# A change to a kernel

A Trainium2 kernel in raw Bass. Each change is traced through the code before it is run; then its result is given, and at the end why.

## The inputs

From the reference program:

~~~python
kernel_name = 'mk_xattn_seq_d2_seqx_r8_94ce6d'
~~~

The reference program's inputs, by name, type and shape:

~~~text
x: float32 [4, 256, 256]
ctx_2048: float32 [4, 256, 256]
mask_BxS2_bf1: bool [4, 256]
L0_xattn_Wq: float32 [256, 256]
L0_xattn_Wk: float32 [256, 256]
L0_xattn_Wv: float32 [256, 256]
L0_xattn_Wo: float32 [256, 256]
L0_xattn_ln_gamma: float32 [256]
L0_xattn_ln_beta: float32 [256]
L0_xattn_gate: float32 [1]
L1_xattn_ln1_scale: float32 [256]
L1_xattn_ln1_offset: float32 [256]
L1_xattn_wq1: float32 [256, 2048]
L1_xattn_bq1: float32 [2048]
L1_xattn_wk1: float32 [256, 2048]
L1_xattn_bk1: float32 [2048]
L1_xattn_wv1: float32 [256, 2048]
L1_xattn_bv1: float32 [2048]
L1_xattn_wo1: float32 [2048, 256]
L1_xattn_bo1: float32 [256]
L1_xattn_bias_k1: float32 [1, 1, 16, 128]
L1_xattn_bias_v1: float32 [1, 1, 16, 128]
L1_xattn_ln2_scale: float32 [256]
L1_xattn_ln2_offset: float32 [256]
L1_xattn_wq2: float32 [256, 2048]
L1_xattn_bq2: float32 [2048]
L1_xattn_wk2: float32 [256, 2048]
L1_xattn_bk2: float32 [2048]
L1_xattn_wv2: float32 [256, 2048]
L1_xattn_bv2: float32 [2048]
L1_xattn_wo2: float32 [2048, 256]
L1_xattn_bo2: float32 [256]
L1_xattn_bias_k2: float32 [1, 1, 16, 128]
L1_xattn_bias_v2: float32 [1, 1, 16, 128]
L1_xattn_ln_mlp_scale: float32 [256]
L1_xattn_ln_mlp_offset: float32 [256]
L1_xattn_w_fc1: float32 [256, 1024]
L1_xattn_b_fc1: float32 [1024]
L1_xattn_w_fc2: float32 [1024, 256]
L1_xattn_b_fc2: float32 [256]
~~~

## The kernel

This version passes the check below. Parts that the changes do not touch are left out, as marked.

~~~python
from contextlib import ExitStack
import numpy as np
import concourse.bass as bass
from concourse import mybir
from concourse.alu_op_type import AluOpType as ALU
ACT = mybir.ActivationFunctionType
F32 = mybir.dt.float32
F32R = mybir.dt.float32r
U8 = mybir.dt.uint8
AX_X = mybir.AxisListType.X
P = 128
BATCH, SEQ, HID = 4, 256, 256
KT = HID // P
ROWS = BATCH * SEQ
RT = ROWS // P
HEADS = 16
EPS = 1e-5
HD0 = HID // HEADS
HG0 = 4
NG0 = HEADS // HG0
SCALE0 = float(HD0) ** -0.5
LAYERS = 2
HD = 128
GH = 2
GROUPS = HEADS // GH
GW = GH * HD
SCALE = float(HD) ** -0.5
TOK = SEQ + 1
KW = SEQ + 2
BWR = HEADS + 2
STEPS = 16
BODIES = HEADS * BATCH // STEPS
WO_LAG = 6
TAIL = 3
T_LAG0, PV_LAG0 = 3, 5
TAIL0 = 7
FF = 1024
FT = FF // P
C_V, C_Q, C_K, C_SMALL, C_O, C_BV, C_END = 0, 512, 1024, 1536, 1542, 2054, 2054 + 2 * GH * BWR
C_LN, C_GATE, C_B1, C_MASK, C_COLS = 0, 16, 17, 25, 29
C0_Q, C0_K, C0_V, C0_O, C0_END = 0, 1024, 2048, 2560, 3584
def first_body(j):
    return isinstance(j, int) and j == 0
def build_program(nc, x_rows, x_t, ctx_rows, ctx_t, mask_rows, cols, ident_in, w0, wg, bo18, w2, b2, out):
    with ExitStack() as ctx:
        def sb(name, shape, dt=F32, on=ctx):
            return on.enter_context(nc.sbuf_tensor(name, shape, dt))
        def sem(name):
            return ctx.enter_context(nc.semaphore(name))
        bank = [ctx.enter_context(nc.psum_tensor(f"bank{i}", [P, 512], F32)) for i in range(8)]
        prm = sb("prm", [P, C_COLS])
        ident = sb("ident", [P, P])
        x = sb("x", [P, RT, HID])
        ctxH, ctxL = sb("ctxH", [P, KT, ROWS], F32R), sb("ctxL", [P, KT, ROWS], F32R)
        hH, hL = sb("hH", [P, KT, ROWS], F32R), sb("hL", [P, KT, ROWS], F32R)
        ln_st = sb("ln_st", [P, RT, 6])
        ln_mv = sb("ln_mv", [P, RT, 2])
        ln_sd = sb("ln_sd", [P, RT])
# ... lines 59 to 117 left out
        d_wa, d_wo, d_bo, d_w2, d_b2, d_out, d_w0q, d_xt2 = [
            sem(n) for n in ("d_wa", "d_wo", "d_bo", "d_w2", "d_b2", "d_out", "d_w0q", "d_xt2")]
        ln_stat, ln_agg, ln_sqrt, ln_rcp, ln_xn, ln_tr, ln_y_done, ln_hi, ln_lo = [
            sem(n) for n in ("ln_stat", "ln_agg", "ln_sqrt", "ln_rcp", "ln_xn", "ln_tr", "ln_y_done", "ln_hi", "ln_lo")]
        sp_hi, sp_lo, c_hi, c_lo = sem("sp_hi"), sem("sp_lo"), sem("c_hi"), sem("c_lo")
        mask_s, mask_ready, v0p_zero = sem("mask_s"), sem("mask_ready"), sem("v0p_zero")
# ... lines 124 to 127 left out
        g_qm, g_s, g_max, g_exp, g_rs, g_norm = [
            sem(n) for n in ("g_qm", "g_s", "g_max", "g_exp", "g_rs", "g_norm")]
        g_t, g_pth, g_ptl, g_pv, g_ah, g_al, g_wo, g_add = [
            sem(n) for n in ("g_t", "g_pth", "g_ptl", "g_pv", "g_ah", "g_al", "g_wo", "g_add")]
        w_hi_b = sem("w_hi_b")
        w_hi, w_v, w_q, w_k, w_o, bv_d = sem("w_hi"), sem("w_v"), sem("w_q"), sem("w_k"), sem("w_o"), sem("bv_d")
# ... lines 134 to 144 left out
        def three_passes(pe, dst, lhs, rhs, first, last):
            pe.matmul(dst, lhs[0], rhs[0], start=first, stop=False)
            pe.matmul(dst, lhs[0], rhs[1], start=False, stop=False)
            return pe.matmul(dst, lhs[1], rhs[0], start=False, stop=last)
        SPLITS = [("xt", 0), ("xt", ROWS), ("w0", C0_Q), ("w0", C0_Q + 512), ("xt", 512), ("xt", ROWS + 512)]
        def split_aps(what, c):
            if what == "xt":
                kt, r = divmod(c, ROWS)
                return xt_raw[:, c:c + 512], hH[:, kt, r:r + 512], hL[:, kt, r:r + 512]
            return w0raw[:, c:c + 512], w0H[:, c:c + 512], w0L[:, c:c + 512]
        def projected(i):
            return bank[4 + i % 4 if i < 8 else (4 + i) % 8]
        def v0_part(b, t, g):
            return v0[:, bass.ds(b * 2 + t, 1), g * HG0 * HD0:(g + 1) * HG0 * HD0].rearrange(
                "p t (j d) -> p (t j) d", j=HG0)
        def v0p_part(t, g, lo):
            v = v0p[t][:, g * HG0:(g + 1) * HG0, :]
            return bass.AP(tensor=v.tensor, offset=v.offset + lo * HD0,
                           ap=[list(v.ap[0]), [P + 2 * HD0, HG0], [1, HD0]])
        def step(k):
            return (k // 8) % 2, (k // 4) % 2, (k // 2) % 2, k % 2
        def projects_q(k, first):
            return k % 2 == (1 if first and k < 2 else 0)
        def outputs_at(k, first, last):
            if last and k >= 14:
                return {14: (8,), 15: (9, 10), 16: (11,), 17: (12, 13), 18: (14, 15)}.get(k, ())
            return () if first and k < WO_LAG else (k - WO_LAG,)
        def value_bank(j, m):
            return bank[2] if first_body(j) and m in (1, 3) else bank[6]
        def gated_outputs_at(k, first):
            if k >= HEADS:
                return {17: (0, 1), 18: (2, 3), 19: (4, 5), 22: (6, 7)}.get(k, ())
            return (k - 5,) if 5 <= k < 13 and not first else ()
        def output_bank(m, last):
            return bank[4] if last and m >= 8 and m % 2 == 1 else bank[7]
        block = ctx.enter_context(nc.Block())
        @block.sync
        def _(sp):
            halves = [(xt_raw[:, :].rearrange("p (k r) -> p k r", k=KT)[:, :, h * 512:h * 512 + 512],
                       x_t.rearrange("p (k r) -> p k r", k=KT)[:, :, h * 512:h * 512 + 512]) for h in range(2)]
            sp.dma_start(*halves[0]).then_inc(d_xt, 16)
            sp.dma_start(w0raw[:, C0_Q:C0_K], w0[:, C0_Q:C0_K]).then_inc(d_w0q, 16)
            sp.dma_start(*halves[1]).then_inc(d_xt2, 16)
            sp.dma_start(mask8[:, :], mask_rows).then_inc(d_mask, 16)
            sp.dma_start(prm[:, :], cols).then_inc(d_prm, 16)
            sp.dma_start(ident[:, :], ident_in).then_inc(d_ident, 16)
            sp.dma_start(c_rows[:, :, :], ctx_rows.rearrange("(r p) c -> p r c", p=P)).then_inc(d_crows, 16)
            sp.dma_start(w0raw[:, C0_K:C0_END], w0[:, C0_K:C0_END]).then_inc(d_w0, 16)
            sp.dma_start(ct_raw[:, :], ctx_t).then_inc(d_ct, 16)
            sp.dma_start(x[:, :, :], x_rows.rearrange("(r p) c -> p r c", p=P)).then_inc(d_x, 16)
            sp.dma_start(stage[:, 0:C_O], wg[0, :, 0:C_O]).then_inc(d_wa, 16)
            sp.dma_start(stage[:, C_O:C_END], wg[0, :, C_O:C_END]).then_inc(d_wo, 16)
            sp.wait_ge(g_add, 2 * BATCH)
            sp.dma_start(bo[:, :, :], bo18).then_inc(d_bo, 16)
            sp.dma_start(w2raw[:, :], w2).then_inc(d_w2, 16)
            sp.dma_start(b2b[:, :], b2).then_inc(d_b2, 16)
            with sp.Fori(1, LAYERS * GROUPS + 1) as n:
                sp.wait_ge(w_k, n)
                sp.dma_start(stage[:, 0:C_O], wg[n, :, 0:C_O]).then_inc(d_wa, 16)
                sp.wait_ge(w_o, n)
                sp.dma_start(stage[:, C_O:C_END], wg[n, :, C_O:C_END]).then_inc(d_wo, 16)
            for r in range(RT):
                sp.wait_ge(f2_add, r + 1)
                sp.dma_start(out[r * P:(r + 1) * P, :], res[:, r, :]).then_inc(d_out, 16)
            sp.wait_ge(d_out, 16 * RT)
        @block.tensor
        def _(pe):
            def ln_transposes(n, half):
                pe.wait_ge(ln_xn, n * RT + 4 * half + 4)
                for kt in range(KT):
                    for i in range(4):
                        mm = pe.transpose(bank[2 * half + kt][:, i * P:(i + 1) * P], xn[:, 4 * half + i, kt * P:(kt + 1) * P],
                                          ident[:, :])
                    mm.then_inc(ln_tr, 1)
            def proj_bank(i):
                if 4 <= i < 12:
                    pe.wait_ge(pj_lo, i - 3)
                elif 12 <= i < 16:
                    pe.wait_ge(ln_y_done, i - 11)
                elif i >= 16:
                    pe.wait_ge(pj_lo, i - 7)
                return projected(i)
            def project(i, c0, inH, inL):
                half, g = divmod(i % 8, NG0)
                dst = proj_bank(i)
                for kt in range(KT):
                    c = c0 + kt * 512 + g * P
                    r = slice(half * 512, half * 512 + 512)
                    mm = three_passes(pe, dst[:, :], (w0H[:, c:c + P], w0L[:, c:c + P]),
                                      (inH[:, kt, r], inL[:, kt, r]), kt == 0, kt == KT - 1)
                mm.then_inc(pj_mm, 1)
# ... lines 236 to 258 left out
            pe.wait_ge(pj_lo, 16)
            pe.wait_ge(v0_cp, 6)
            def gated_batch(b, first=False, last=False):
                for k in range(HEADS + (TAIL0 if last else 0)):
                    if k < HEADS:
                        pe.wait_ge(g_qm, b * HEADS + k + 1)
                        if not (first and k < 2):
                            pe.wait_ge(g_max, b * HEADS + k - 1)
                        for qt in range(2):
                            lhs = q0m[:, k % 4, qt * P:(qt + 1) * P]
                            dst = bank[k % 2][:, qt * SEQ:(qt + 1) * SEQ]
                            pe.matmul(dst, lhs, k0H[:, k // HG0, bass.ds(b * SEQ, SEQ)], start=True, stop=False)
                            mm = pe.matmul(dst, lhs, k0L[:, k // HG0, bass.ds(b * SEQ, SEQ)], start=False, stop=True)
                        mm.then_inc(g_s, 1)
                    for c in gated_outputs_at(k, first):
                        g, qt = divmod(c, 2)
                        before = NG0 if k < HEADS else 0
                        pe.wait_ge(g_al, b * NG0 - before + g + 1)
                        q = slice(qt * P, (qt + 1) * P)
                        w = C0_O + g * HID
                        mm = three_passes(pe, bank[6 + qt][:, 0:HID], (a0H[:, g, q], a0L[:, g, q]),
                                          (w0H[:, w:w + HID], w0L[:, w:w + HID]), g == 0, g == NG0 - 1)
                        if g == NG0 - 1:
                            mm.then_inc(g_wo, 1)
                    m = k - PV_LAG0
                    if (m >= 0 or not first) and m < HEADS:
                        n, head = b * HEADS + m, m % HEADS
                        g = head // HG0
                        if head % HG0 == 0:
                            pe.wait_ge(vp_lo, b * NG0 + m // HG0 + 1)
                            if not (first and m < 2 * HG0):
                                pe.wait_ge(g_al, b * NG0 + m // HG0 - 1)
                        pe.wait_ge(g_ptl, n + 1)
                        for tt in range(2):
                            for i, src in enumerate((pt0H, pt0L)):
                                mm = pe.matmul(bank[4 + g % 2][:, 0:SEQ], v0p[tt][:, head, :],
                                               src[:, head % 2, tt * SEQ:(tt + 1) * SEQ],
                                               start=(head % HG0 == 0 and tt == 0 and i == 0),
                                               stop=(head % HG0 == HG0 - 1 and tt == 1 and i == 1))
                        mm.then_inc(g_pv, 1)
                    m = k - T_LAG0
                    if (m >= 0 or not first) and m < HEADS:
                        n = b * HEADS + m
                        pe.wait_ge(g_norm, n + 1)
                        if first and m < 2:
                            pe.wait_ge(v0_cp, 8)
                        else:
                            pe.wait_ge(g_ptl, n - 1)
                        for tt in range(2):
                            for qt in range(2):
                                mm = pe.transpose(bank[2 + m % 2][:, tt * SEQ + qt * P:tt * SEQ + (qt + 1) * P],
                                                  p0[:, m % 4, qt, tt * P:(tt + 1) * P], ident[:, :])
                        mm.then_inc(g_t, 1)
            gated_batch(0, first=True)
            with pe.Fori(1, BATCH - 1) as b:
                gated_batch(b)
            gated_batch(BATCH - 1, last=True)
            pe.wait_ge(g_add, 2 * BATCH)
            def weights(part, slot, c, n):
                o = {"v": 0, "q": 512, "k": 1024, "o": 1536}[part] + c
                return wH[slot][:, o:o + n], wL[slot][:, o:o + n]
            def project_v(L, j, m):
                slot, bp = (m // 8) % 2, (m // 4) % 2
                if m % 8 == 0:
                    pe.wait_ge(w_v, L * GROUPS + j * 2 + m // 8 + 1)
                if not (first_body(j) and m < 2):
                    before = 1 if first_body(j) and m < 5 else 0
                    pe.wait_ge(v_lo, L * 64 + j * STEPS + m - before)
                r = slice((bp * 4 + m % 4) * P, (bp * 4 + m % 4 + 1) * P)
                for kt in range(KT):
                    mm = three_passes(pe, value_bank(j, m)[:, 0:GW], (ctxH[:, kt, r], ctxL[:, kt, r]),
                                      weights("v", slot, kt * GW, GW), kt == 0, kt == KT - 1)
                mm.then_inc(v_mm, 1)
            def project_qk(L, j, u, is_q):
                slot, bp, h = (u // 4) % 2, (u // 2) % 2, u % 2
                ready, free, done, to = (w_q, q_lo, q_mm, 4) if is_q else (w_k, k_lo, k_mm, 5)
                if is_q and u == 2 and first_body(j):
                    pe.wait_ge(ln_lo, (L + 1) * 4 + 4)
                if u % 4 == 0:
                    pe.wait_ge(ready, L * GROUPS + j * 2 + u // 4 + 1)
                if not (first_body(j) and u == 0):
                    pe.wait_ge(free, L * 32 + j * 8 + u)
                inH, inL = (hH, hL) if is_q else (ctxH, ctxL)
                r = slice(bp * 512, bp * 512 + 512)
                for kt in range(KT):
                    if is_q and u == 0 and first_body(j):
                        pe.wait_ge(ln_lo, (L + 1) * 4 + kt + 1)
                    mm = three_passes(pe, bank[to][:, :], weights("q" if is_q else "k", slot, kt * GW + h * HD, HD),
                                      (inH[:, kt, r], inL[:, kt, r]), kt == 0, kt == KT - 1)
                mm.then_inc(done, 1)
            def scores(L, j, k):
                slot = (k // 2) % 2
                if k % 2 == 0:
                    pe.wait_ge(q_lo, L * 32 + j * 8 + k // 2 + 1)
                    pe.wait_ge(k_lo, L * 32 + j * 8 + k // 2 + 1)
                    pe.wait_ge(kb_cp, L * 32 + j * 8 + k // 2 + 1)
                if not (first_body(j) and k == 0):
                    pe.wait_ge(s_exp, L * 64 + j * STEPS + k)
                b = k % 2
# ... lines 358 to 362 left out
            def values(L, j, k):
# ... lines 364 to 366 left out
                pe.wait_ge(v_lo, L * 64 + j * STEPS + k // 4 * 4 + b * 2 + 2)
                if first_body(j) and k == 0:
                    pe.wait_ge(ln_y_done, (L + 1) * 4 + 4)
                else:
# ... lines 371 to 377 left out
            def transposes(L, j, k):
                pe.wait_ge(s_norm, L * 64 + j * STEPS + k + 1)
                if first_body(j) and k == 0:
                    pe.wait_ge(ln_y_done, (L + 1) * 4 + 3)
                else:
                    pe.wait_ge(pt_lo, L * 64 + j * STEPS + k)
                for tt in range(2):
                    for qt in range(2):
                        mm = pe.transpose(bank[2][:, tt * SEQ + qt * P:tt * SEQ + (qt + 1) * P],
                                          pr[:, k % 2, qt, tt * P:(tt + 1) * P], ident[:, :])
                mm.then_inc(t_mm, 1)
            def output(L, j, m, last):
# ... lines 390 to 393 left out
                if last and m >= 8:
                    pe.wait_ge(x_add, L * 64 + j * STEPS + (m - 1 if m >= 10 else 8))
                elif not (first_body(j) and m == 0):
                    pe.wait_ge(x_add, L * 64 + j * STEPS + m)
                k = m + WO_LAG
                if k < STEPS and k % 8 == 0 or (first_body(j) and m == 0):
                    pe.wait_ge(bw_add, L * GROUPS + j * 2 + k // 8 + 1)
                dst, bias = output_bank(m, last)[:, 0:HID], last and m >= 8
                if bias:
                    rt = m - 8
                    pe.wait_ge(pbt_cp, L * 2 + rt // 4 + 1)
                    pe.matmul(dst, pbT[:, rt * P:(rt + 1) * P], bw[:, :], start=True, stop=False)
                pe.wait_ge(a_lo, L * 64 + j * STEPS + m // 4 * 4 + 3 + b)
                for h in range(GH):
# ... lines 408 to 411 left out
            def bias_product(L, j, g):
                pe.wait_ge(w_o, L * GROUPS + j * 2 + g + 1)
                if not (first_body(j) and g == 0):
                    pe.wait_ge(x_add, L * 64 + j * STEPS + 8 * g - WO_LAG)
                for h in range(GH):
                    c = slice(h * BWR, (h + 1) * BWR)
                    mm = three_passes(pe, bank[7][0:BWR, 0:HID], (bvH[:, g, c], bvL[:, g, c]),
                                      weights("o", g, h * HID, HID), h == 0, h == GH - 1)
                mm.then_inc(bw_mm, 1)
            def bias_token(L, half):
                pe.wait_ge(s_pb, L * 64 + 60 + 4 * half)
                pe.wait_ge(v_lo, L * 64 + 64)
                if half == 1:
                    pe.wait_ge(pbt_cp, L * 2 + 1)
                for i in range(4):
                    mm = pe.transpose(bank[6][0:BWR, i * P:(i + 1) * P], pb[:, 4 * half + i, :], ident[:, :])
                mm.then_inc(pbt_mm, 1)
# ... lines 429 to 491 left out
        def _(act):
            def load_table(func):
                act.activation(unread[:, :], prm[:, C_MASK:C_MASK + 1], func)
            def ln_sqrts(n, half):
                act.wait_ge(ln_agg, n * 4 + 2 * half + 2)
                h = slice(4 * half, 4 * half + 4)
                act.activation(ln_sd[:, h], ln_sd[:, h], ACT.Sqrt).then_inc(ln_sqrt, 1)
            def ln_his(n, half, kts=range(KT)):
                for kt in kts:
                    u = 2 * half + kt
                    act.wait_ge(ln_tr, n * 4 + u + 1)
                    if not (first_body(n) and half == 0):
                        act.wait_ge(ln_lo, n * 4 + u - 1)
                    act.nop(nofuse=True)
                    c = C_LN + n * 4 + kt
                    act.activation(ln_y[:, kt, :], bank[2 * half + kt][:, :], ACT.Identity, bias=prm[:, bass.ds(c + 2, 1)],
                                   scale=prm[:, bass.ds(c, 1)]).then_inc(ln_y_done, 1)
                    act.wait_ge(ln_y_done, n * 4 + u + 1)
                    dst = (anH if first_body(n) else hH)[:, kt, half * 512:half * 512 + 512]
                    act.activation(dst, ln_y[:, kt, :], ACT.Copy).then_inc(ln_hi, 1)
            def split_his(parts):
                for what, c in parts:
                    src, hi, _ = split_aps(what, c)
                    act.activation(hi, src, ACT.Copy).then_inc(sp_hi, 1)
            def project_hi(i):
                act.wait_ge(pj_mm, i + 1)
                half, g = divmod(i % 8, NG0)
                dst = (q0 if i < 8 else k0H)[:, g, half * 512:half * 512 + 512]
                act.activation(dst.bitcast(F32R), projected(i)[:, :], ACT.Copy).then_inc(pj_hi, 1)
# ... lines 521 to 539 left out
            for i in range(8, 16):
                project_hi(i)
            act.activation(prm[:, C_GATE:C_GATE + 1], prm[:, C_GATE:C_GATE + 1], ACT.Tanh).then_inc(gate_t, 1)
            def spread_v_hi(b, g):
                for t in range(2):
                    a = act.activation(v0p_part(t, g, 0), v0_part(b, t, g), ACT.Copy)
                a.then_inc(vp_hi, 1)
# ... lines 547 to 555 left out
            def gated_batch(b, first=False, last=False):
                for k in range(HEADS + (TAIL0 if last else 0)):
                    m = k - T_LAG0
                    if (m >= 0 or not first) and m < HEADS:
                        n = b * HEADS + m
                        act.wait_ge(g_t, n + 1)
                        if not (first and m < 2):
                            act.wait_ge(g_pv, n - 1)
                        act.activation(pt0H[:, m % 2, :], bank[2 + m % 2][:, :], ACT.Copy).then_inc(g_pth, 1)
                    if k < HEADS:
                        n = b * HEADS + k
                        act.wait_ge(g_max, n + 1)
                        if not (first and k < 4):
                            act.wait_ge(g_t, n - 3)
                        for qt in range(2):
                            e = act.activation(p0[:, k % 4, qt, :], s0[:, k % 2, qt, :], ACT.Exp,
                                               bias=nb[:, k % 4, qt:qt + 1], scale=-1.0,
                                               accum_out=sm[:, k % 4, qt:qt + 1])
                        e.then_inc(g_exp, 1)
                    m = k - PV_LAG0
                    if (m >= 0 or not first) and m < HEADS and m % HG0 == HG0 - 1:
                        g = m // HG0
                        act.wait_ge(g_pv, b * HEADS + m + 1)
                        act.activation(a0H[:, g % NG0, :], bank[4 + g % 2][:, 0:SEQ], ACT.Copy).then_inc(g_ah, 1)
                    if last and k == 17:
                        ln_sqrts(1, 0)
                    if k % HG0 == 0 and k < HEADS and not (last and k == 12):
                        g = k // HG0 + 1
                        if not (first and g < NG0):
                            act.wait_ge(g_pv, b * HEADS + 4 * (g - NG0) + 4)
                        spread_v_hi(b + g // NG0, g % NG0)
            gated_batch(0, first=True)
            with act.Fori(1, BATCH - 1) as b:
                gated_batch(b)
            gated_batch(BATCH - 1, last=True)
            def body(L, j, first=False, last=False):
                for k in range(STEPS + (TAIL if last else 0)):
                    if k < STEPS:
                        act.wait_ge(s_nb, L * 64 + j * STEPS + k + 1)
                        if not (first_body(j) and k < 2):
                            act.wait_ge(t_mm, L * 64 + j * STEPS + k - 1)
                            act.wait_ge(s_pb, L * 64 + j * STEPS + k - 1)
                        for qt in range(2):
                            e = act.activation(pr[:, k % 2, qt, :], bank[qt][:, 0:TOK], ACT.Exp,
                                               bias=nb[:, k % 2, qt:qt + 1], scale=SCALE,
# ... lines 601 to 628 left out
            def project_v_hi(L, j, m):
                act.wait_ge(v_mm, L * 64 + j * STEPS + m + 1)
                act.activation(vH[:, (m // 4) % 2, m % 4, :], value_bank(j, m)[:, 0:GW], ACT.Copy).then_inc(v_hi, 1)
            def project_qk_hi(L, j, u, is_q):
                g, h = (u // 4) % 2, u % 2
                if is_q:
                    act.wait_ge(q_mm, L * 32 + j * 8 + u + 1)
                    act.activation(qH[:, u % 2, :], bank[4][:, :], ACT.Identity,
                                   bias=small[:, g, h:h + 1]).then_inc(q_hi, 1)
                else:
                    act.wait_ge(k_mm, L * 32 + j * 8 + u + 1)
                    act.activation(kH[:, u % 2, :, 0:SEQ], bank[5][:, :].rearrange("p (b t) -> p b t", b=2),
                                   ACT.Identity, bias=small[:, g, 2 + h:3 + h]).then_inc(k_hi, 1)
# ... lines 642 to 651 left out
                body(L, 0, first=True)
                with act.Fori(1, BODIES - 1) as j:
                    body(L, j)
                body(L, BODIES - 1, last=True)
            ln_his(LAYERS + 1, 0)
            ln_sqrts(LAYERS + 1, 1)
            for i in range(2 * FT):
                if i == 4:
                    ln_his(LAYERS + 1, 1)
                f = i % FT
                act.wait_ge(f1_mm, i + 1)
                if i >= 2:
                    act.wait_ge(f1_lo, i - 1)
                act.activation(gel[:, i % 2, :], bank[4 + i % 2][:, :], ACT.Gelu,
                               bias=prm[:, C_B1 + f:C_B1 + f + 1]).then_inc(f1_gelu, 1)
        @block.vector
        def _(dve):
            def ln_stats(n, r, src):
                st = ln_st[:, r, :] if isinstance(r, int) else ln_st[:, r, :].rearrange("p r s -> p (r s)")
                dve.bn_stats(st, src).then_inc(ln_stat, 1)
            def ln_vars(n, half):
                h = slice(4 * half, 4 * half + 4)
                dve.wait_ge(ln_stat, n * RT + 4 * half + 4)
                dve.nop(nofuse=True)
                for r in range(4 * half, 4 * half + 4):
                    ag = dve.bn_aggr(ln_mv[:, r, :], ln_st[:, r, :])
                ag.then_inc(ln_agg, 1)
                dve.wait_ge(ln_agg, n * 4 + 2 * half + 1)
                dve.tensor_scalar(ln_sd[:, h], ln_mv[:, h, 1], EPS, None, ALU.add).then_inc(ln_agg, 1)
            def ln_norms(n, half, src):
                h = slice(4 * half, 4 * half + 4)
                dve.wait_ge(ln_sqrt, n * 2 + half + 1)
                dve.reciprocal(ln_rs[:, h], ln_sd[:, h]).then_inc(ln_rcp, 1)
                dve.wait_ge(ln_rcp, n * 2 + half + 1)
                for r in range(4 * half, 4 * half + 4):
                    dve.tensor_scalar(xn[:, r, :], src[:, r, :], ln_mv[:, r, 0:1], ln_rs[:, r:r + 1],
                                      ALU.subtract, ALU.mult).then_inc(ln_xn, 1)
            def ln_los(n, half, kts=range(KT)):
                H, Lo = (anH, anL) if first_body(n) else (hH, hL)
                for kt in kts:
                    dve.wait_ge(ln_hi, n * 4 + 2 * half + kt + 1)
                    r = slice(half * 512, half * 512 + 512)
                    dve.tensor_tensor(Lo[:, kt, r], ln_y[:, kt, :], as_f32(H[:, kt, r]),
                                      ALU.subtract).then_inc(ln_lo, 1)
            def split_los(parts, n0):
                for n, (what, c) in enumerate(parts):
                    src, hi, lo = split_aps(what, c)
                    dve.wait_ge(sp_hi, n0 + n + 1)
                    dve.tensor_tensor(lo, src, as_f32(hi), ALU.subtract).then_inc(sp_lo, 1)
            def project_lo(i):
                half, g = divmod(i % 8, NG0)
                r = slice(half * 512, half * 512 + 512)
                dve.wait_ge(pj_hi, i + 1)
                if i < 8:
                    dve.tensor_tensor(q0[64:P, g, r], projected(i)[64:P, :], q0[64:P, g, r],
                                      ALU.subtract).then_inc(pj_lo, 1)
                else:
                    dve.tensor_tensor(k0L[:, g, r], projected(i)[:, :], as_f32(k0H[:, g, r]),
                                      ALU.subtract).then_inc(pj_lo, 1)
# ... lines 711 to 713 left out
            for r in range(RT):
                ln_stats(0, r, c_rows[:, r, :])
                if r == 3:
                    ln_vars(0, 0)
# ... lines 718 to 730 left out
            project_lo(9)
            dve.wait_ge(d_mask, 16)
            dve.tensor_copy(maskb[:, :], mask8[:, :]).then_inc(mask_s, 1)
            dve.wait_ge(mask_s, 1)
            dve.tensor_scalar(maskb[:, :], maskb[:, :], 1.0, 3.0e38, ALU.subtract, ALU.mult).then_inc(mask_s, 1)
            dve.wait_ge(mask_s, 2)
            dve.tensor_scalar(maskb[:, :], maskb[:, :], 10.0, None, ALU.mult).then_inc(mask_ready, 1)
            for i in range(10, 16):
                project_lo(i)
            dve.wait_ge(mask_ready, 1)
            dve.wait_ge(d_x, 16)
            dve.wait_ge(gate_t, 1)
            dve.wait_ge(v0_cp, 8)
            def spread_v_lo(b, g):
                dve.wait_ge(vp_hi, b * NG0 + g + 1)
                for t in range(2):
                    a = dve.tensor_tensor(v0p_part(t, g, 1), v0_part(b, t, g), as_f32(v0p_part(t, g, 0)), ALU.subtract)
                a.then_inc(vp_lo, 1)
            def final_stats(rt):
                dve.wait_ge(g_add, rt + 1)
                dve.nop(nofuse=True)
                ln_stats(1, bass.ds(rt, 1), x[:, bass.ds(rt, 1), :].rearrange("p r c -> p (r c)"))
            def gated_batch(b, first=False, last=False):
                if not first:
                    dve.wait_ge(g_max, b * HEADS)
                dve.tensor_copy(maskc[:, :], maskb[:, bass.ds(b * SEQ, SEQ)]).then_inc(mk_cp, 1)
                dve.wait_ge(mk_cp, b + 1)
                for k in range(HEADS + (TAIL0 if last else 0)):
                    if k < HEADS:
                        n = b * HEADS + k
                        dve.wait_ge(g_s, n + 1)
                        if not (first and k < 2):
                            dve.wait_ge(g_exp, n - 1)
                        dve.nop(nofuse=True)
                        for qt in range(2):
                            t = dve.tensor_tensor_reduce(
                                out=s0[:, k % 2, qt, :], in0=bank[k % 2][:, qt * SEQ:(qt + 1) * SEQ],
                                in1=maskc[:, :], scale=-1.0, scalar=3.0e38, op0=ALU.add, op1=ALU.min,
                                accum_out=nb[:, k % 4, qt:qt + 1])
                        t.then_inc(g_max, 1)
                    m = k - 1
                    if (m >= 0 or not first) and m < HEADS:
                        n = b * HEADS + m
                        dve.wait_ge(g_exp, n + 1)
                        if not (first and m < 4):
                            dve.wait_ge(g_norm, n - 3)
                        dve.reciprocal(rs[:, m % 4, :], sm[:, m % 4, :]).then_inc(g_rs, 1)
                    m = k - PV_LAG0 - 1
                    if (m >= 0 or not first) and m < HEADS and m % HG0 == HG0 - 1:
                        g = m // HG0
                        dve.wait_ge(g_ah, b * NG0 + g + 1)
                        dve.tensor_tensor(a0L[:, g % NG0, :], bank[4 + g % 2][:, 0:SEQ], as_f32(a0H[:, g % NG0, :]),
                                          ALU.subtract).then_inc(g_al, 1)
                    m = k - T_LAG0
                    if (m >= 0 or not first) and m < HEADS:
                        dve.wait_ge(g_pth, b * HEADS + m + 1)
                        dve.tensor_tensor(pt0L[:, m % 2, :], bank[2 + m % 2][:, :], as_f32(pt0H[:, m % 2, :]),
                                          ALU.subtract).then_inc(g_ptl, 1)
                    if k % HG0 == 1 and k < HEADS and not (last and k == 13):
                        g = k // HG0 + 1
                        spread_v_lo(b + g // NG0, g % NG0)
                    for c in gated_outputs_at(k if k >= HEADS else k - 1, first):
                        qt = c - 6
                        if qt < 0:
                            continue
                        rt = (b * 2 - 2 if k < HEADS else b * 2) + qt
                        dve.wait_ge(g_wo, rt + 1)
                        dve.scalar_tensor_tensor(x[:, bass.ds(rt, 1), :].rearrange("p r c -> p (r c)"),
                                                 bank[6 + qt][:, 0:HID], prm[:, C_GATE:C_GATE + 1],
                                                 x[:, bass.ds(rt, 1), :].rearrange("p r c -> p (r c)"),
                                                 ALU.mult, ALU.add).then_inc(g_add, 1)
                        if last and k >= HEADS:
                            final_stats(rt)
                    if k in (14, 15) and not first:
                        final_stats(b * 2 - 2 + k - 14)
                    if last and k == 16:
                        ln_vars(1, 0)
                    if last and k == 18:
                        ln_norms(1, 0, x)
            spread_v_lo(0, 0)
            gated_batch(0, first=True)
            with dve.Fori(1, BATCH - 1) as b:
                gated_batch(b)
            gated_batch(BATCH - 1, last=True)
            ln_vars(1, 1)
            def project_v_lo(L, j, m):
                dve.wait_ge(v_hi, L * 64 + j * STEPS + m + 1)
                s = (m // 4) % 2
                dve.tensor_tensor(vL[:, s, m % 4, :], value_bank(j, m)[:, 0:GW], as_f32(vH[:, s, m % 4, :]),
                                  ALU.subtract).then_inc(v_lo, 1)
            def project_qk_lo(L, j, u, is_q):
                g, h = (u // 4) % 2, u % 2
                if is_q:
                    dve.wait_ge(q_hi, L * 32 + j * 8 + u + 1)
                    dve.scalar_tensor_tensor(qL[:, u % 2, :], bank[4][:, :], small[:, g, h:h + 1],
                                             as_f32(qH[:, u % 2, :]), ALU.add, ALU.subtract).then_inc(q_lo, 1)
                else:
                    dve.wait_ge(k_hi, L * 32 + j * 8 + u + 1)
                    dve.scalar_tensor_tensor(kL[:, u % 2, :, 0:SEQ], bank[5][:, :].rearrange("p (b t) -> p b t", b=2),
                                             small[:, g, 2 + h:3 + h], as_f32(kH[:, u % 2, :, 0:SEQ]),
                                             ALU.add, ALU.subtract).then_inc(k_lo, 1)
            def add_output(L, j, m, last):
                rt = (m // 4) % 2 * 4 + m % 4
                dve.wait_ge(o_mm, L * 64 + j * STEPS + m + 1)
                dve.tensor_tensor(x[:, rt, :], output_bank(m, last)[:, 0:HID], x[:, rt, :], ALU.add).then_inc(x_add, 1)
            def final_rows(L, j, ms):
                for m in ms:
                    rt = m - 8
                    dve.wait_ge(x_add, L * 64 + j * STEPS + m + 1)
                    ln_stats(L + 2, rt, x[:, rt, :])
            def body(L, j, first=False, last=False):
                for k in range(STEPS + (TAIL + 1 if last else 0)):
                    if k < STEPS:
# ... lines 844 to 848 left out
                        dve.tensor_scalar(nb[:, k % 2, :], mx[:, k % 2, :], -SCALE, None,
                                          ALU.mult).then_inc(s_nb, 1)
                    if (k + 3 < STEPS or not last) and not (first and k < 2):
                        project_v_lo(L, j, k + 3)
# ... lines 853 to 861 left out
                    if k < STEPS and k % 8 == 0:
                        dve.wait_ge(bw_mm, L * GROUPS + j * 2 + k // 8 + 1)
                        other = bo[:, L, :] if first and k == 0 else bw[:, :]
                        dve.tensor_tensor(bw[:, :], bank[7][0:BWR, 0:HID], other, ALU.add).then_inc(bw_add, 1)
                    if first and k == 1:
                        ln_los(L + 1, 1, (0,))
# ... lines 868 to 905 left out
            for i in range(2 * FT):
                if i == 4:
                    ln_los(LAYERS + 1, 1)
                if 6 <= i < 6 + RT:
                    dve.tensor_tensor(x[:, i - 6, :], x[:, i - 6, :], b2b[:, :], ALU.add).then_inc(m_xb, 1)
                half, f = divmod(i, FT)
                r = slice(half * 512, half * 512 + 512)
# ... lines 913 to 917 left out
            for r in range(RT):
                dve.wait_ge(f2_mm, r + 1)
                dve.tensor_tensor(res[:, r, :], bank[6 + r % 2][:, 0:HID], x[:, r, :], ALU.add).then_inc(f2_add, 1)
        @block.gpsimd
        def _(pool):
            def split(src, hi, lo, count, hi_sem, lo_sem):
                pool.tensor_scalar(hi, src, 1.0, 1.0, ALU.mult, ALU.mult).then_inc(hi_sem, 1)
                pool.wait_ge(hi_sem, count)
                pool.nop(nofuse=True)
                return pool.tensor_tensor(lo, src, as_f32(hi), ALU.subtract).then_inc(lo_sem, 1)
            pool.wait_ge(d_w0, 16)
            pool.nop(nofuse=True)
            for i in range(5):
                c = slice(C0_K + i * 512, C0_K + (i + 1) * 512)
                split(w0raw[:, c], w0H[:, c], w0L[:, c], i + 1, c_hi, c_lo)
            pool.wait_ge(d_ct, 16)
            pool.nop(nofuse=True)
            for i in range(4):
                kt, r = divmod(i * 512, ROWS)
                split(ct_raw[:, i * 512:(i + 1) * 512], ctxH[:, kt, r:r + 512], ctxL[:, kt, r:r + 512],
                      i + 6, c_hi, c_lo)
            pool.wait_ge(pj_mm, 8)
            pool.nop(nofuse=True)
            for t in range(2):
                z = pool.memset(as_f32(v0p[t]), 0.0)
            z.then_inc(v0p_zero, 1)
            def masked_q(b, k):
                pool.tensor_tensor(q0m[:, k % 4, :], q0[:, k // HG0, bass.ds(b * SEQ, SEQ)],
                                   prm[:, C_MASK + k % HG0:C_MASK + k % HG0 + 1].to_broadcast([P, SEQ]),
                                   ALU.mult).then_inc(g_qm, 1)
            def gated_batch(b, first=False, last=False):
                for k in range(HEADS + (1 if last else 0)):
                    if k < HEADS and not (last and k + 2 >= HEADS):
                        if not (first and k < 2):
                            pool.wait_ge(g_s, b * HEADS + k - 1)
                            pool.nop(nofuse=True)
                        masked_q(b + (k + 2) // HEADS, (k + 2) % HEADS)
                    m = k - 1
                    if m >= 0 or not first:
                        pool.wait_ge(g_rs, b * HEADS + m + 1)
                        pool.nop(nofuse=True)
                        for qt in range(2):
                            t = pool.tensor_scalar(p0[:, m % 4, qt, :], p0[:, m % 4, qt, :], rs[:, m % 4, qt:qt + 1],
                                                   1.0, ALU.mult, ALU.mult)
                        t.then_inc(g_norm, 1)
            def split_v(n, g):
                pool.wait_ge(d_wa, n * 16 + 16)
                pool.nop(nofuse=True)
                pool.tensor_copy(small[:, g, :], stage[:, C_SMALL:C_O])
                split(stage[:, C_SMALL + 4:C_O], kbH[:, g, :], kbL[:, g, :], n * 6 + 1, w_hi, w_hi_b)
                split(stage[:, C_V:C_Q], wH[g][:, 0:512], wL[g][:, 0:512], n * 6 + 2, w_hi, w_v)
            def split_q(n, g):
                split(stage[:, C_Q:C_K], wH[g][:, 512:1024], wL[g][:, 512:1024], n * 6 + 3, w_hi, w_q)
            def split_k(n, g):
                split(stage[:, C_K:C_SMALL], wH[g][:, 1024:1536], wL[g][:, 1024:1536], n * 6 + 4, w_hi, w_k)
            def split_o(n, g):
                pool.wait_ge(d_wo, n * 16 + 16)
                pool.nop(nofuse=True)
                pool.tensor_tensor(bv[:, :], stage[:, C_BV:C_BV + GH * BWR], stage[:, C_BV + GH * BWR:C_END],
                                   ALU.subtract).then_inc(bv_d, 1)
                pool.wait_ge(bv_d, n + 1)
                pool.nop(nofuse=True)
                split(bv[:, :], bvH[:, g, :], bvL[:, g, :], n * 6 + 5, w_hi, w_hi_b)
                split(stage[:, C_O:C_BV], wH[g][:, 1536:2048], wL[g][:, 1536:2048], n * 6 + 6, w_hi, w_o)
            pool.wait_ge(sp_lo, 6)
            pool.wait_ge(pj_lo, 8)
            pool.nop(nofuse=True)
            masked_q(0, 0)
            masked_q(0, 1)
# ... lines 987 to 993 left out
            split_o(0, 0)
            pool.wait_ge(g_add, 2 * BATCH)
            pool.nop(nofuse=True)
            pool.memset(pb[:, :, HEADS:BWR], 1.0).then_inc(pb_ones, 1)
            def key_bias(L, j, u):
                g, h = (u // 4) % 2, u % 2
                pool.wait_ge(w_hi_b, L * GROUPS * 2 + j * 4 + (u // 4) * 2 + 1)
                pool.nop(nofuse=True)
                if not (first_body(j) and u < 2):
                    pool.wait_ge(s_mm, L * 64 + j * STEPS + 2 * (u - 1))
                pool.nop(nofuse=True)
                for dst, src in ((kH, kbH), (kL, kbL)):
                    t = pool.tensor_copy(dst[:, u % 2, :, SEQ:KW], as_r(src, g, h))
                t.then_inc(kb_cp, 1)
            def as_r(src, g, h):
                return src[:, g, h:h + 1].unsqueeze(2).to_broadcast([P, 2, 2])
            def body(L, j, first=False, last=False):
                for k in range(STEPS):
# ... lines 1012 to 1014 left out
                    pool.wait_ge(s_rs, L * 64 + j * STEPS + k + 1)
                    pool.nop(nofuse=True)
                    for qt in range(2):
                        t = pool.tensor_scalar(pr[:, k % 2, qt, :], pr[:, k % 2, qt, :], rs[:, k % 2, qt:qt + 1], 1.0,
                                               ALU.mult, ALU.mult)
                    t.then_inc(s_norm, 1)
                    pool.wait_ge(s_norm, L * 64 + j * STEPS + k + 1)
                    pool.nop(nofuse=True)
                    rt = (bp * 2 + b) * 2
                    head = j * 4 + slot * 2 + h
                    pool.tensor_copy(pb[:, rt:rt + 2, bass.ds(head, 1)], pr[:, k % 2, :, SEQ:TOK]).then_inc(s_pb, 1)
                    g = k // 8
                    n = L * GROUPS + j * 2 + g + 1
# ... lines 1028 to 1041 left out
            pool.wait_ge(d_w2, 16)
            pool.nop(nofuse=True)
            for i in range(4):
                c = slice(i * 512, (i + 1) * 512)
                split(w2raw[:, c], w2H[:, c], w2L[:, c], i + 1, m_whi, m_w)
def _by_partition(a):
    n = a.shape[0] // P
    return np.ascontiguousarray(a.reshape(n, P, a.shape[1]).transpose(1, 0, 2)).reshape(P, -1)
def _layout(i):
    f = {k: np.asarray(v) for k, v in i.items()}
# ... lines 1052 to 1059 left out
    cols.append(f[pre + "b_fc1"].reshape(FT, P).T)
    own = (np.arange(P)[:, None] // HD0) % HG0 == np.arange(HG0)[None, :]
    cols.append(np.where(own, np.float32(SCALE0), np.float32(0)))
    cols = np.ascontiguousarray(np.concatenate(cols, axis=1))
    def twice(w):
        t = w.T.reshape(KT, P, NG0, 1, HG0 * HD0)
        return np.broadcast_to(t, (KT, P, NG0, 2, HG0 * HD0)).transpose(1, 0, 2, 3, 4).reshape(P, -1)
    wo = f["L0_xattn_Wo"].T.reshape(NG0, HG0, 1, HD0, HID)
    wo = np.broadcast_to(wo, (NG0, HG0, 2, HD0, HID)).transpose(1, 2, 3, 0, 4).reshape(P, -1)
    w0 = np.ascontiguousarray(np.concatenate(
        [twice(f["L0_xattn_Wq"]), twice(f["L0_xattn_Wk"]), _by_partition(f["L0_xattn_Wv"].T), wo], axis=1))
# ... lines 1071 to 1073 left out
        get = lambda name: f[f"{pre}{name}{n + 1}"]
# ... lines 1075 to 1105 left out
def kernel(**inputs):
# ... lines 1107 to 1110 left out
    for name, a in _layout(inputs).items():
        a = np.ascontiguousarray(a)
        arrays[name] = a
        args[name] = nc.dram_tensor(name, a.shape, mybir.dt.from_np(a.dtype), kind="ExternalInput").ap()
    out = nc.dram_tensor("out", (ROWS, HID), F32, kind="ExternalOutput").ap()
# ... lines 1116 to 1119 left out
~~~

## The check

Each version is built for the chip and then run in the instruction-level simulator with its race detector on. The run must end, and the outputs must be finite and agree with the reference within bounds. A version can fail by a data race, a semaphore race, a deadlock, NaN or inf, wrong values, a read of memory that it has not written, or a refusal by the build. The simulator fills memory that was never written with NaN and refuses most reads of bytes that still belong to an earlier tile.

## Change 1, to the kernel above

~~~diff
--- before.py
+++ after.py
@@ -170,7 +170,7 @@
                 return {14: (8,), 15: (9, 10), 16: (11,), 17: (12, 13), 18: (14, 15)}.get(k, ())
             return () if first and k < WO_LAG else (k - WO_LAG,)
         def value_bank(j, m):
-            return bank[2] if first_body(j) and m in (1, 3) else bank[6]
+            return {1: bank[2], 3: bank[3]}.get(m, bank[6]) if first_body(j) else bank[6]
         def gated_outputs_at(k, first):
             if k >= HEADS:
                 return {17: (0, 1), 18: (2, 3), 19: (4, 5), 22: (6, 7)}.get(k, ())
@@ -321,7 +321,7 @@
                 slot, bp = (m // 8) % 2, (m // 4) % 2
                 if m % 8 == 0:
                     pe.wait_ge(w_v, L * GROUPS + j * 2 + m // 8 + 1)
-                if not (first_body(j) and m < 2):
+                if not (first_body(j) and m in (0, 1, 3)):
                     before = 1 if first_body(j) and m < 5 else 0
                     pe.wait_ge(v_lo, L * 64 + j * STEPS + m - before)
                 r = slice((bp * 4 + m % 4) * P, (bp * 4 + m % 4 + 1) * P)
@@ -579,7 +579,7 @@
                         act.activation(a0H[:, g % NG0, :], bank[4 + g % 2][:, 0:SEQ], ACT.Copy).then_inc(g_ah, 1)
                     if last and k == 17:
                         ln_sqrts(1, 0)
-                    if k % HG0 == 0 and k < HEADS and not (last and k == 12):
+                    if k % HG0 == 2 and k < HEADS and not (last and k == 14):
                         g = k // HG0 + 1
                         if not (first and g < NG0):
                             act.wait_ge(g_pv, b * HEADS + 4 * (g - NG0) + 4)
@@ -667,8 +667,7 @@
         @block.vector
         def _(dve):
             def ln_stats(n, r, src):
-                st = ln_st[:, r, :] if isinstance(r, int) else ln_st[:, r, :].rearrange("p r s -> p (r s)")
-                dve.bn_stats(st, src).then_inc(ln_stat, 1)
+                dve.bn_stats(ln_st[:, r, :], src).then_inc(ln_stat, 1)
             def ln_vars(n, half):
                 h = slice(4 * half, 4 * half + 4)
                 dve.wait_ge(ln_stat, n * RT + 4 * half + 4)
@@ -746,10 +745,12 @@
                 for t in range(2):
                     a = dve.tensor_tensor(v0p_part(t, g, 1), v0_part(b, t, g), as_f32(v0p_part(t, g, 0)), ALU.subtract)
                 a.then_inc(vp_lo, 1)
-            def final_stats(rt):
-                dve.wait_ge(g_add, rt + 1)
-                dve.nop(nofuse=True)
-                ln_stats(1, bass.ds(rt, 1), x[:, bass.ds(rt, 1), :].rearrange("p r c -> p (r c)"))
+            def add_gated(row_tile, qt):
+                rt = row_tile + qt
+                dve.wait_ge(g_wo, rt + 1)
+                rows = x[:, bass.ds(rt, 1), :].rearrange("p r c -> p (r c)")
+                dve.scalar_tensor_tensor(rows, bank[6 + qt][:, 0:HID], prm[:, C_GATE:C_GATE + 1], rows,
+                                         ALU.mult, ALU.add).then_inc(g_add, 1)
             def gated_batch(b, first=False, last=False):
                 if not first:
                     dve.wait_ge(g_max, b * HEADS)
@@ -786,24 +787,18 @@
                         dve.wait_ge(g_pth, b * HEADS + m + 1)
                         dve.tensor_tensor(pt0L[:, m % 2, :], bank[2 + m % 2][:, :], as_f32(pt0H[:, m % 2, :]),
                                           ALU.subtract).then_inc(g_ptl, 1)
-                    if k % HG0 == 1 and k < HEADS and not (last and k == 13):
+                    if k % HG0 == 3 and k < HEADS and not (last and k == 15):
                         g = k // HG0 + 1
                         spread_v_lo(b + g // NG0, g % NG0)
-                    for c in gated_outputs_at(k if k >= HEADS else k - 1, first):
-                        qt = c - 6
-                        if qt < 0:
-                            continue
-                        rt = (b * 2 - 2 if k < HEADS else b * 2) + qt
-                        dve.wait_ge(g_wo, rt + 1)
-                        dve.scalar_tensor_tensor(x[:, bass.ds(rt, 1), :].rearrange("p r c -> p (r c)"),
-                                                 bank[6 + qt][:, 0:HID], prm[:, C_GATE:C_GATE + 1],
-                                                 x[:, bass.ds(rt, 1), :].rearrange("p r c -> p (r c)"),
-                                                 ALU.mult, ALU.add).then_inc(g_add, 1)
-                        if last and k >= HEADS:
-                            final_stats(rt)
-                    if k in (14, 15) and not first:
-                        final_stats(b * 2 - 2 + k - 14)
-                    if last and k == 16:
+                    if k in (12, 14) and not first:
+                        add_gated(b * 2 - 2, k // 2 - 6)
+                    if k == 22:
+                        add_gated(b * 2, 0)
+                        add_gated(b * 2, 1)
+                    for rt in {16: (0, 1), 17: (2, 3), 19: (4, 5)}.get(k, ()):
+                        dve.wait_ge(g_add, rt + 1)
+                        ln_stats(1, rt, x[:, rt, :])
+                    if last and k == 17:
                         ln_vars(1, 0)
                     if last and k == 18:
                         ln_norms(1, 0, x)
@@ -812,6 +807,9 @@
             with dve.Fori(1, BATCH - 1) as b:
                 gated_batch(b)
             gated_batch(BATCH - 1, last=True)
+            for rt in (6, 7):
+                dve.wait_ge(g_add, rt + 1)
+                ln_stats(1, rt, x[:, rt, :])
             ln_vars(1, 1)
             def project_v_lo(L, j, m):
                 dve.wait_ge(v_hi, L * 64 + j * STEPS + m + 1)
~~~

### Trace

1. The diff in order:
 - `value_bank`: first-body m=3 moves from bank[2] to bank[3].
 - `project_v`: m=3 of a first body no longer waits on `v_lo`.
 - ACT `gated_batch`: `spread_v_hi` moves from k%4==0 to k%4==2, skipping k=14 in the last batch.
 - `ln_stats`: the rearrange for a dynamic r goes.
 - `final_stats` is removed and `add_gated` is new (`g_wo`, banks 6/7, x, `g_add`).
 - DVE `gated_batch`: `spread_v_lo` moves to k%4==3. The gated adds move from k=12,13 to k=12,14, and the tail adds to k=22. Statistics run at k=16,17,19 and `ln_vars(1, 0)` at k=17.
 - After the last batch, statistics for rows 6 and 7.

2. Value banks. In a first body, m=0 is bank 6, m=1 bank 2, m=2 bank 6 (waits `v_lo` L*64+1, m=0 drained), m=3 bank 3, m=4 bank 6 (waits L*64+3, m=2 drained). No two undrained projections share a bank. ACT and DVE use the same `value_bank`, so the readers follow. In layer 0, PE has passed `pe.wait_ge(g_add, 2 * BATCH)`, after all DVE drains of bank 3 by `g_ptl`. In layer 1, the order against the last `values` drain and the LN transposes into banks 2 and 3 rests on left-out lines. The printed wait in `output`, m=14, is `a_lo` L*64+j*STEPS+12+3+b, behind the drains if the prologue follows it. Not decided further.

3. Spread moves. ACT k=2,6,10,14 give g=1,2,3,4; DVE does the same at k=3,7,11,15. PE first needs group 1 at m=4, k=9, with `vp_lo` b*4+2, produced at DVE k=3. Group 0 of b+1 is needed at k=5 of b+1 and is produced at k=15 of b. Reuse: ACT at k=14 waits `g_pv` 16b+4, so heads 0..3 are finished; at k=2 it waits 16b-8, heads 4..7 of b-1. The last batch skips k=14 and k=15 together, so the `vp_hi` and `vp_lo` counts agree. DVE at k=3 waits for ACT's k=2, which needs `g_max` from DVE k=2 and earlier PE work. No cycle.

4. `ln_stats` with an integer r: the printed callers use Python ints (r in range, `rt = m - 8`, the new literals). `ln_st[:, r, :]` is [128, 6], which suits `bn_stats`. The only dynamic caller was `final_stats`, now gone.

5. Counts of `g_add`. Batches 1, 2, 3 add rows 0..5 by `add_gated(b * 2 - 2, k // 2 - 6)`: k=12 gives qt=0, k=14 gives qt=1. k=22 adds rows 6 and 7. Total 8, as `2 * BATCH` requires. The k=22 case exists only in the last batch, where TAIL0=7 gives k up to 22, and PE issues c=6,7 at k=22, so `g_wo` reaches 8.

6. Statistics. Rows 0,1 at k=16, 2,3 at k=17, each after a `g_add` wait. `ln_vars(1, 0)` at k=17 waits `ln_stat` 8+4=12, all issued before it. ACT `ln_sqrts(1, 0)` at k=17 waits on DVE's k=17, whose inputs (`g_ah` from ACT k=16, `g_pth` for m=14 from earlier in ACT k=17) are already issued. Closed.

7. The DVE read of bank 7 moved from k=13 to k=14. Does PE start the next group in bank 7 only after that read? Middle case: PE writes bank 7 again at k=6 of body b+1 (c=1). There `pe.wait_ge(g_max, b * HEADS + k - 1)` demands 16(b+1)+5, signalled by DVE in iteration 4 of b+1, far behind iteration 14 of b on an in-order queue. Closed.

8. Last batch, b=3. `gated_outputs_at(17)` is (0, 1). For c=1: g=0, qt=1, `before`=0, so PE waits `g_al` 12+0+1=13. It then writes `bank[7]` with start on the first pass. `g_al` 13 comes from DVE m=3, k=9, before iteration 14, so this wait does not help.

9. What else has PE waited for by then?
 - k=15: `g_max` 48+14=62, signalled in DVE iteration 13.
 - k=16: no scores (k<HEADS is false) and no outputs.
 - k=16, PV m=11: m%4=3, so only `g_ptl` 48+12=60. DVE issues that in iteration 14 (m=11=14-3), but above the line `if k in (12, 14) and not first`.
 - k=16, transposes m=13: `g_norm` 62 and `g_ptl` 60. Pool gives `g_norm` 62 after `g_rs` 62, which DVE issues in iteration 14 for m=13, again above `add_gated`.
 - k=17: outputs come first in the iteration, before the PV waits of m=12 (`vp_lo` 16, `g_al` 14, `g_ptl` 61).

10. So the latest DVE point known to PE at its k=17 write of bank 7 is `g_ptl` for m=11. The next DVE instruction, `add_gated(4, 1)`, reads `bank[6 + 1][:, 0:HID]` for row 5 and increments `g_add` 6. PE does not wait on `g_add` until after the batch. ACT offers no path either, since PE takes nothing from ACT directly here. Before the change the same read sat in iteration 13, ahead of `g_rs` 62 and `g_ptl` 60, so those waits covered it. Bank 6 at k=12 is still covered, by `g_max` 62.

11. The effect: the PE write of group 0 for batch 3, columns 0..255 of bank 7, and the DVE read of the batch 2 sum in the same bytes have no ordering. In likely timing DVE reads first, because PE has PV, transposes and the c=0 passes to run, so values could come out right. But the Trainium skill's PSUM page asks for semaphore guarding per bank and quadrant, and here no chain exists.

12. Weighing: the spreads, counts and statistics close, and bank 3 in layer 1 rests partly on unseen lines. The unguarded reuse of bank 7 at PE k=17 of the last batch stands on printed lines alone and holds on every schedule as a missing order. The forecast is a report by the race detector on bank 7, with no hang or refusal expected earlier.

Verdict before the run: it fails with a data race (chance of passing: 10 in 100).

### Result

The version failed with a data race.

~~~text
PsumBankConflict: PSUM bank conflict (core 0): PE WRITE(bank7) and the earlier DVE READ(bank7) both use PSUM bank 7, partitions 0-31, and nothing orders them: the earlier instruction is DVE instruction #487 and engine PE is only synchronized with DVE instructions through #486.
Prior Instruction I-6556 : DVE TensorScalarPtr wait:S[g_wo]>=6 out=[dt.float32@x_set+1280:[[2048, 128], [1, 256]]] in=[dt.float32@bank7_set:[[512, 128], [1, 256]], dt.float32@prm_set+16:[[29, 128], [1, 1]], dt.float32@x_set+1280:[[2048, 128], [1, 256]]] op0=AluOpType.mult reverse0=False op1=AluOpType.add reverse1=False apply_transpose=False is_tensor_scalar_addr=False is_scalar_tensor_tensor=True is_tensor_tensor_scan=False negate_second_output=False  update:S[g_add]++1
Current Instruction I-1263 :  PE Matmult wait:S[g_al]>=13 out=[dt.float32@bank7_set:[[512, 128], [1, 256]]] in=[dt.float32r@w0H_set+2560:[[3584, 128], [1, 256]], dt.float32r@a0H_set+128:[[1024, 128], [1, 128]]] start_tensor_calc=True stop_tensor_calc=False tile_size=(128, 128) tile_position=(0, 0) 
~~~

## Trying a fix

Step 10 found this. DVE #487, with `g_wo>=6`, is row 5's `add_gated` at k=14; PE's ordering ends at #486, the `g_ptl` subtraction. The matmul after `g_al>=13` overwrites bank 7. PE must wait for `g_add` 6 there, which keeps the new k=14 placement.

~~~diff
--- before.py
+++ after.py
@@ -275,4 +275,6 @@
                         before = NG0 if k < HEADS else 0
                         pe.wait_ge(g_al, b * NG0 - before + g + 1)
+                        if c == 1 and k >= HEADS:
+                            pe.wait_ge(g_add, b * 2)
                         q = slice(qt * P, (qt + 1) * P)
                         w = C0_O + g * HID
~~~

At k=17, c=1, PE now waits for `g_add` 6, raised by the bank 7 read itself. That add needs only `g_wo` 6 from PE k=12 and earlier work, so no cycle forms; the k=6 use of c=1 is excluded. Counts stay unchanged, and bank 6 was already covered by `g_max` 62. The main remaining risk is a hidden conflict on bank 3 around first-body value projections, whose surrounding lines are partly left out. Chance of passing: 82 in 100.

The patched version passed the check.

The run confirms that `g_add` 6 orders PE's bank 7 write behind row 5's read; the patched version was not run on a chip. It cures the fault and gives up only PE starting c=1 before that add. The bank 3 conflict feared in the forecast was not reported. One slip: "needs only `g_wo` 6 from PE k=12 and earlier work". In queue order the add also stands behind `g_s` 63 from PE k=14, still before k=17.

## Why change 1 failed

The deciding rule comes from the message and the Trainium skill's PSUM page: order accesses by bank and quadrant. Before the change the read stood in iteration 13, so waits on later DVE work covered it. On a chip that page gives a collision error or wrong read data if the two overlap, and a write landing first would destroy row 5's sum. The hazard is real; whether the timing meets it is not run.

The trace in hindsight. The forecast of the trace was right, and steps 8 to 10 decided it. One slip in step 1 has no effect on the verdict: the tail adds did not move to k=22, since the old loop over `gated_outputs_at(k if k >= HEADS else k - 1, first)` already ran them there.

Step 2 left bank 3 in layer 1 open because whether the prologue follows that wait in `output` rests on left-out lines. The failing run does not settle that, but the patched version keeps the new `value_bank` and passed, so the checker has no objection there. The same pass bears out the closures of the moved spreads, the `g_add` counts and the statistics. Step 11's remark that DVE probably reads first is a guess about timing; it was not run on a chip.

To carry over. When a read of a PSUM bank moves later in one engine's loop, find the next access to that bank and quadrant by another engine, reads included, also in the tail where the schedule differs, and check that a wait which that other engine has passed by then is signalled, directly or through a chain over other engines, by the read itself or by a later compute instruction or drain (not a bare trailing nop) of the reading engine.
